# Split of embedding lookups between one-hot selection and indirect gathers, per unit of the batch, in the DLRM tower kernel

A Trainium2 kernel in raw Bass, reviewed for correctness before it was run.

## The reference

~~~python
import numpy as np
import jax
import jax.numpy as jnp
def _softmax(x, axis=-1):
    return jax.nn.softmax(x, axis=axis)
def _gelu(x):
    return jax.nn.gelu(x, approximate=True)
def _silu(x):
    return jax.nn.silu(x)
def _sigmoid(x):
    return jax.nn.sigmoid(x)
def _layernorm(x, axis=-1, eps=1e-05):
    m = jnp.mean(x, axis=axis, keepdims=True)
    v = jnp.var(x, axis=axis, keepdims=True)
    return (x - m) / jnp.sqrt(v + eps)
def _scatter_add(tgt, idx, src, axis=0):
    return tgt.at[idx].add(src)
def _segment_sum(src, seg, n):
    return jax.ops.segment_sum(src, seg, n)
kernel_name = 'mk_dlrm_tower_d1_rec_r8_87a5d5'
def setup_inputs(seed: int=0):
    np.random.seed(seed)
    _w = jnp.asarray
    def _rec_inputs():
        import jax
        import jax.numpy as jnp
        _tk = jax.random.key(seed)
        dense_ctx = jax.random.normal(jax.random.fold_in(_tk, 190), (2048, 16), jnp.float32)
        ids = jnp.stack([jax.random.randint(jax.random.fold_in(_tk, 200 + f), (2048,), 0, v, jnp.int32) for f, v in enumerate([1250, 1250, 1250, 12500, 125000, 1250, 125000, 1000, 1000, 1000, 125000, 1000, 1000, 1250, 1250, 1000, 1250, 1000, 1000, 12500, 1000, 1250, 1000, 1250, 1000, 1000, 12500, 1000, 1000, 1250, 1250, 1250])], axis=1)
        tbl_0 = 0.05 * jax.random.normal(jax.random.fold_in(_tk, 500 + 0), (1250, 64), jnp.float32)
        tbl_1 = 0.05 * jax.random.normal(jax.random.fold_in(_tk, 500 + 1), (1250, 64), jnp.float32)
        tbl_2 = 0.05 * jax.random.normal(jax.random.fold_in(_tk, 500 + 2), (1250, 64), jnp.float32)
        tbl_3 = 0.05 * jax.random.normal(jax.random.fold_in(_tk, 500 + 3), (12500, 64), jnp.float32)
        tbl_4 = 0.05 * jax.random.normal(jax.random.fold_in(_tk, 500 + 4), (125000, 64), jnp.float32)
        tbl_5 = 0.05 * jax.random.normal(jax.random.fold_in(_tk, 500 + 5), (1250, 64), jnp.float32)
        tbl_6 = 0.05 * jax.random.normal(jax.random.fold_in(_tk, 500 + 6), (125000, 64), jnp.float32)
        tbl_7 = 0.05 * jax.random.normal(jax.random.fold_in(_tk, 500 + 7), (1000, 64), jnp.float32)
        tbl_8 = 0.05 * jax.random.normal(jax.random.fold_in(_tk, 500 + 8), (1000, 64), jnp.float32)
        tbl_9 = 0.05 * jax.random.normal(jax.random.fold_in(_tk, 500 + 9), (1000, 64), jnp.float32)
        tbl_10 = 0.05 * jax.random.normal(jax.random.fold_in(_tk, 500 + 10), (125000, 64), jnp.float32)
        tbl_11 = 0.05 * jax.random.normal(jax.random.fold_in(_tk, 500 + 11), (1000, 64), jnp.float32)
        tbl_12 = 0.05 * jax.random.normal(jax.random.fold_in(_tk, 500 + 12), (1000, 64), jnp.float32)
        tbl_13 = 0.05 * jax.random.normal(jax.random.fold_in(_tk, 500 + 13), (1250, 64), jnp.float32)
        tbl_14 = 0.05 * jax.random.normal(jax.random.fold_in(_tk, 500 + 14), (1250, 64), jnp.float32)
        tbl_15 = 0.05 * jax.random.normal(jax.random.fold_in(_tk, 500 + 15), (1000, 64), jnp.float32)
        tbl_16 = 0.05 * jax.random.normal(jax.random.fold_in(_tk, 500 + 16), (1250, 64), jnp.float32)
        tbl_17 = 0.05 * jax.random.normal(jax.random.fold_in(_tk, 500 + 17), (1000, 64), jnp.float32)
        tbl_18 = 0.05 * jax.random.normal(jax.random.fold_in(_tk, 500 + 18), (1000, 64), jnp.float32)
        tbl_19 = 0.05 * jax.random.normal(jax.random.fold_in(_tk, 500 + 19), (12500, 64), jnp.float32)
        tbl_20 = 0.05 * jax.random.normal(jax.random.fold_in(_tk, 500 + 20), (1000, 64), jnp.float32)
        tbl_21 = 0.05 * jax.random.normal(jax.random.fold_in(_tk, 500 + 21), (1250, 64), jnp.float32)
        tbl_22 = 0.05 * jax.random.normal(jax.random.fold_in(_tk, 500 + 22), (1000, 64), jnp.float32)
        tbl_23 = 0.05 * jax.random.normal(jax.random.fold_in(_tk, 500 + 23), (1250, 64), jnp.float32)
        tbl_24 = 0.05 * jax.random.normal(jax.random.fold_in(_tk, 500 + 24), (1000, 64), jnp.float32)
        tbl_25 = 0.05 * jax.random.normal(jax.random.fold_in(_tk, 500 + 25), (1000, 64), jnp.float32)
        tbl_26 = 0.05 * jax.random.normal(jax.random.fold_in(_tk, 500 + 26), (12500, 64), jnp.float32)
        tbl_27 = 0.05 * jax.random.normal(jax.random.fold_in(_tk, 500 + 27), (1000, 64), jnp.float32)
        tbl_28 = 0.05 * jax.random.normal(jax.random.fold_in(_tk, 500 + 28), (1000, 64), jnp.float32)
        tbl_29 = 0.05 * jax.random.normal(jax.random.fold_in(_tk, 500 + 29), (1250, 64), jnp.float32)
        tbl_30 = 0.05 * jax.random.normal(jax.random.fold_in(_tk, 500 + 30), (1250, 64), jnp.float32)
        tbl_31 = 0.05 * jax.random.normal(jax.random.fold_in(_tk, 500 + 31), (1250, 64), jnp.float32)
        _rk = jax.random.fold_in(_tk, 7)
        W_top1 = 0.0441942 * jax.random.normal(jax.random.fold_in(_tk, 801), (512, 512), jnp.float32)
        W_top2 = 0.0441942 * jax.random.normal(jax.random.fold_in(_tk, 802), (512, 256), jnp.float32)
        W_top3 = 0.0625 * jax.random.normal(jax.random.fold_in(_tk, 803), (256, 1), jnp.float32)
        b_top1 = jnp.zeros((512,), jnp.float32)
        b_top2 = jnp.zeros((256,), jnp.float32)
        return (dense_ctx, ids, tbl_0, tbl_1, tbl_2, tbl_3, tbl_4, tbl_5, tbl_6, tbl_7, tbl_8, tbl_9, tbl_10, tbl_11, tbl_12, tbl_13, tbl_14, tbl_15, tbl_16, tbl_17, tbl_18, tbl_19, tbl_20, tbl_21, tbl_22, tbl_23, tbl_24, tbl_25, tbl_26, tbl_27, tbl_28, tbl_29, tbl_30, tbl_31, W_top1, b_top1, W_top2, b_top2, W_top3)
    dense_ctx, ids, tbl_0, tbl_1, tbl_2, tbl_3, tbl_4, tbl_5, tbl_6, tbl_7, tbl_8, tbl_9, tbl_10, tbl_11, tbl_12, tbl_13, tbl_14, tbl_15, tbl_16, tbl_17, tbl_18, tbl_19, tbl_20, tbl_21, tbl_22, tbl_23, tbl_24, tbl_25, tbl_26, tbl_27, tbl_28, tbl_29, tbl_30, tbl_31, W_top1, b_top1, W_top2, b_top2, W_top3 = _rec_inputs()
    def _L0_rec_setup():
        import jax, jax.numpy as jnp
        import numpy as np
        NUM_FIELDS = 32
        key = jax.random.key(seed)
        x = jax.random.normal(key, (2048, NUM_FIELDS, 64), dtype=jnp.float32)
        return {'x': x}
    _L0_rec_all = _L0_rec_setup()
    _L0_rec_in = {k: v for k, v in _L0_rec_all.items() if k in ()}
    del _L0_rec_all
    return {'dense_ctx': dense_ctx, 'ids': ids, 'tbl_0': tbl_0, 'tbl_1': tbl_1, 'tbl_2': tbl_2, 'tbl_3': tbl_3, 'tbl_4': tbl_4, 'tbl_5': tbl_5, 'tbl_6': tbl_6, 'tbl_7': tbl_7, 'tbl_8': tbl_8, 'tbl_9': tbl_9, 'tbl_10': tbl_10, 'tbl_11': tbl_11, 'tbl_12': tbl_12, 'tbl_13': tbl_13, 'tbl_14': tbl_14, 'tbl_15': tbl_15, 'tbl_16': tbl_16, 'tbl_17': tbl_17, 'tbl_18': tbl_18, 'tbl_19': tbl_19, 'tbl_20': tbl_20, 'tbl_21': tbl_21, 'tbl_22': tbl_22, 'tbl_23': tbl_23, 'tbl_24': tbl_24, 'tbl_25': tbl_25, 'tbl_26': tbl_26, 'tbl_27': tbl_27, 'tbl_28': tbl_28, 'tbl_29': tbl_29, 'tbl_30': tbl_30, 'tbl_31': tbl_31, 'W_top1': W_top1, 'b_top1': b_top1, 'W_top2': W_top2, 'b_top2': b_top2, 'W_top3': W_top3}
def reference(dense_ctx, ids, tbl_0, tbl_1, tbl_2, tbl_3, tbl_4, tbl_5, tbl_6, tbl_7, tbl_8, tbl_9, tbl_10, tbl_11, tbl_12, tbl_13, tbl_14, tbl_15, tbl_16, tbl_17, tbl_18, tbl_19, tbl_20, tbl_21, tbl_22, tbl_23, tbl_24, tbl_25, tbl_26, tbl_27, tbl_28, tbl_29, tbl_30, tbl_31, W_top1, b_top1, W_top2, b_top2, W_top3):
    import jax
    import jax.numpy as jnp
    def _L0_rec_ref(x):
        import jax, jax.numpy as jnp
        import numpy as np
        NUM_FIELDS = 32
        n = x.shape[1]
        gram = jnp.einsum('bnd,bmd->bnm', x, x)
        rows, cols = jnp.triu_indices(n, k=1)
        inner_product = gram[:, rows, cols][..., None]
        return inner_product
    e = jnp.stack([tbl_0[ids[:, 0]], tbl_1[ids[:, 1]], tbl_2[ids[:, 2]], tbl_3[ids[:, 3]], tbl_4[ids[:, 4]], tbl_5[ids[:, 5]], tbl_6[ids[:, 6]], tbl_7[ids[:, 7]], tbl_8[ids[:, 8]], tbl_9[ids[:, 9]], tbl_10[ids[:, 10]], tbl_11[ids[:, 11]], tbl_12[ids[:, 12]], tbl_13[ids[:, 13]], tbl_14[ids[:, 14]], tbl_15[ids[:, 15]], tbl_16[ids[:, 16]], tbl_17[ids[:, 17]], tbl_18[ids[:, 18]], tbl_19[ids[:, 19]], tbl_20[ids[:, 20]], tbl_21[ids[:, 21]], tbl_22[ids[:, 22]], tbl_23[ids[:, 23]], tbl_24[ids[:, 24]], tbl_25[ids[:, 25]], tbl_26[ids[:, 26]], tbl_27[ids[:, 27]], tbl_28[ids[:, 28]], tbl_29[ids[:, 29]], tbl_30[ids[:, 30]], tbl_31[ids[:, 31]]], axis=1)
    z = _L0_rec_ref(e)
    z = z.reshape(z.shape[0], -1)
    h = jnp.concatenate([z, dense_ctx], axis=1)
    h = jnp.maximum(h @ W_top1 + b_top1, 0.0)
    h = jnp.maximum(h @ W_top2 + b_top2, 0.0)
    y = h @ W_top3
    return y
_drawn_inputs = setup_inputs
def setup_inputs(seed=0):
    import zlib
    import numpy as np
    out = dict(_drawn_inputs(seed))
    spreads = {'b_top1': (0.0, 0.1), 'b_top2': (0.0, 0.1)}
    factors = {}
    for name, (base, spread) in spreads.items():
        noise = np.random.default_rng([zlib.crc32(name.encode()), seed]).standard_normal(out[name].shape)
        drawn = base * np.exp(spread * noise) if base else spread * noise
        out[name] = jnp.asarray(drawn.astype(out[name].dtype))
    for name, factor in factors.items():
        out[name] = (out[name] * factor).astype(out[name].dtype)
    return out
~~~

## The kernel before

This version passed the check below.

~~~python
from contextlib import ExitStack
import concourse.bass as bass
from concourse import mybir
F32 = mybir.dt.float32
F16 = mybir.dt.float16
BF16 = mybir.dt.bfloat16
I32 = mybir.dt.int32
ALU = mybir.AluOpType
ACT = mybir.ActivationFunctionType
BATCH, FIELDS, DIM, CTX = 2048, 32, 64, 16
P = 128
UNIT = 512
UNITS = BATCH // UNIT
HALF = UNIT // 2
ROUNDS = 2
KROWS = 125
PARTS = 3
SELECTED = [7, 8, 9, 11, 12, 15, 17, 18, 20, 22, 24, 25, 27, 28, 30, 31]
GATHERED = [f for f in range(FIELDS) if f not in SELECTED]
ORDER = GATHERED + SELECTED
N_SEL, N_GAT = len(SELECTED), len(GATHERED)
SHIFTED = (1, 2)
ROWS_OF = GATHERED + SELECTED[-2:]
N_ROWS = len(ROWS_OF)
ALL_PAIRS, ALL_TURNS = N_SEL // 2, N_GAT // 4 + 1
RING = 4
WIDE = 2
STAGE_SLOTS = 4
Q = 4
H1, H2 = 512, 256
J1, J2 = H1 // P, H2 // P
G_PITCH = 64
HALF_I = 8
CHUNKS = 4
LAST = UNITS - 1
PASSES = [(u, 0, UNIT) for u in range(LAST)] + [(LAST, HALF * r, HALF) for r in range(ROUNDS)]
MOVES = 3 * Q
PAIRS = [ALL_PAIRS - (u in SHIFTED) for u in range(UNITS)]
TURNS = [ALL_TURNS - (u not in SHIFTED) for u in range(UNITS)]
PAIRS_TO = [sum(PAIRS[:u]) for u in range(UNITS + 1)]
TURNS_TO = [ROUNDS * sum(TURNS[:u]) for u in range(UNITS + 1)]
def sel_no(u, g):
    return PAIRS_TO[u] + g
def gat_no(u, r, x):
    return TURNS_TO[u] + TURNS[u] * r + x
def units_with_pair(u, g):
    return sum(g < PAIRS[v] for v in range(u))
def units_with_turn(u, x):
    return sum(x < TURNS[v] for v in range(u))
def turn_slots(x):
    return slice(4 * x, min(4 * x + 4, N_ROWS))
def turn_columns(x):
    return slice(4 * x, 4 * x + 4) if 4 * x < N_GAT else slice(FIELDS - 2, FIELDS)
def emptied_no(u, r, b):
    return 2 * (ROUNDS * u + r) + b
def half_no(u, k, half):
    return 2 * (2 * PAIRS_TO[u] + k) + half
def pair_row(n, m):
    n, m = min(n, m), max(n, m)
    return n * (2 * FIELDS - 1 - n) // 2 + m - n - 1
def dlrm_tower_kernel(nc, chunks, ctx_t, ids_gat, ids_sel, tables, packed, w1, b1, w2, b2, w3, out):
    first_chunk = [sum(chunks[:k]) for k in range(N_SEL)]
    halves = [((0, c // 2), (c // 2, c)) for c in chunks]
    half_most = max(b - a for h in halves for a, b in h)
    pair_chunks = [(first_chunk[2 * g], chunks[2 * g] + chunks[2 * g + 1]) for g in range(ALL_PAIRS)]
    pair_most = max(k for _, k in pair_chunks)
    with ExitStack() as ctx:
        def sb(name, shape, dt):
            return ctx.enter_context(nc.sbuf_tensor(name, shape, dt))
        def psum(name, shape, dt):
            return ctx.enter_context(nc.psum_tensor(name, shape, dt))
        def sem(name):
            return ctx.enter_context(nc.semaphore(name))
        ident = sb("ident", [P, P], F32)
        row_ids = {c: sb(f"row_ids{c}", [P, c], F32) for c in sorted(set(chunks))}
        gat_ids = sb("gat_ids", [P, UNITS * ROUNDS * 2 * N_ROWS], I32)
        sel_ids = sb("sel_ids", [P, N_SEL * BATCH // P], I32)
        sel_f16 = sb("sel_f16", [P, N_SEL * BATCH // P], F16)
        ids_wide = sb("ids_wide", [P, N_SEL, UNIT], F16)
        tabs = sb("tabs", [P, sum(chunks), PARTS, DIM], BF16)
        onehot = sb("onehot", [P, RING, half_most, UNIT], BF16)
        rows = sb("rows", [P, ROUNDS, N_ROWS, 2, DIM], F32)
        vecs = sb("vecs", [P, HALF, FIELDS], F32)
        work = sb("work", [P, FIELDS * P + Q * UNIT], F32)
        gram_sb = work[:, 0:FIELDS * P].rearrange("p (m x) -> p m x", m=FIELDS)
        z = work[:, FIELDS * P:].rearrange("p (c x) -> p c x", c=Q)
        gram_rows = gram_sb.rearrange("p m (r h i) -> p r h m i", r=ROUNDS, h=2)
        stage = [work[:, pair_most * DIM * t:pair_most * DIM * (t + 1)].rearrange("p (k d) -> p k d", d=DIM)
                 for t in range(STAGE_SLOTS)]
        w1_sb = sb("w1_sb", [P, Q, H1], F32)
        w2_sb = sb("w2_sb", [P, J1, H2], F32)
        w3_sb = sb("w3_sb", [P, J2], F32)
        b1_sb = sb("b1_sb", [P, J1], F32)
        b2_sb = sb("b2_sb", [P, J2], F32)
        h1 = sb("h1", [P, J1, UNIT], F32)
        h2 = sb("h2", [P, J2, UNIT], F32)
        y = [sb(f"y{b}", [1, UNIT], F32) for b in range(2)]
        sel_ps = psum("sel_ps", [P, 2, 512], F32)
        gat_ps = psum("gat_ps", [P, 2, 512], F32)
        gram_ps = psum("gram_ps", [P, 2, 16, FIELDS], F32)
        tower_ps = psum("tower_ps", [P, 2, UNIT], F32)
        ids_scratch = nc.dram_tensor("ids_scratch", (UNITS, N_SEL, UNIT), F16, kind="Internal").ap()
        products = [nc.dram_tensor(f"products{u}", ((FIELDS + 1) * G_PITCH, UNIT), F32, kind="Internal").ap()
                    for u in range(UNITS)]
        gat_ids_in = [sem(f"gat_ids_in{i}") for i in range(2)]
        sel_ids_in = sem("sel_ids_in")
        sel_f16_ready = sem("sel_f16_ready")
        scratch_out = sem("scratch_out")
        wide_in = [sem(f"wide_in{w}") for w in range(N_SEL // WIDE)]
        stage_in = [sem(f"stage_in{t}") for t in range(STAGE_SLOTS)]
        w_in = sem("w_in")
        ident_zero = sem("ident_zero")
        ident_ready = sem("ident_ready")
        row_ids_ready = sem("row_ids_ready")
        hi_ready = sem("hi_ready")
        rest_ready = sem("rest_ready")
        mid_ready = sem("mid_ready")
        tabs_ready = sem("tabs_ready")
        onehot_ready = sem("onehot_ready")
        onehot_used = sem("onehot_used")
        rows_in = [[sem(f"rows_in{r}_{x}") for x in range(ALL_TURNS)] for r in range(ROUNDS)]
        sel_emptied = sem("sel_emptied")
        gat_full = sem("gat_full")
        gat_emptied = sem("gat_emptied")
        gram_full = sem("gram_full")
        gram_emptied = sem("gram_emptied")
        products_out = sem("products_out")
        z_in = [sem(f"z_in{b}") for b in range(2)]
        h1_full = sem("h1_full")
        h1_ready = sem("h1_ready")
        h2_full = sem("h2_full")
        h2_ready = sem("h2_ready")
        y_full = sem("y_full")
        y_ready = sem("y_ready")
        y_out = [sem(f"y_out{b}") for b in range(2)]
        block = ctx.enter_context(nc.Block())
        @block.sync
        def _(sp):
            def load_stage(g):
                c0, k = pair_chunks[g]
                if g >= STAGE_SLOTS:
                    sp.wait_ge(tabs_ready, g - STAGE_SLOTS + 1)
                sp.dma_start(stage[g % STAGE_SLOTS][:, 0:k, :], packed[:, c0:c0 + k, :])\
                  .then_inc(stage_in[g % STAGE_SLOTS], 16)
            def load_wide(u, w):
                last = [v for v in range(u) if w < PAIRS[v]][-1:]
                for v in last:
                    sp.wait_ge(onehot_ready, half_no(v, WIDE * w + WIDE - 1, 1) + 1)
                sp.dma_start(ids_wide[:, WIDE * w:WIDE * w + WIDE, :],
                             ids_scratch[u, WIDE * w:WIDE * w + WIDE, :].partition_broadcast(P))\
                  .then_inc(wide_in[w], 16)
            def rows_out(u, s, of, to):
                g = products[u][0:FIELDS * G_PITCH, :].rearrange("(n t) x -> n t x", t=G_PITCH)
                half = FIELDS // 2
                low, high = slice(32 * s, 32 * s + half), slice(32 * s + half, 32 * s + 32)
                sp.dma_start(g[0:half, 1:FIELDS, to], gram_sb[low, 1:FIELDS, of]).then_inc(products_out, 16)
                sp.dma_start(g[half:, half + 1:FIELDS, to], gram_sb[high, half + 1:FIELDS, of])\
                  .then_inc(products_out, 16)
                sp.dma_start(g[half:, FIELDS:FIELDS + half - 1, to], gram_sb[high, 0:half - 1, of])\
                  .then_inc(products_out, 16)
            def rows_back(v):
                u, x0, width = PASSES[v]
                at = slice(x0, x0 + width)
                if v > 0:
                    sp.wait_ge(h1_full, J1 * min(v, LAST))
                sp.dma_start(z[P - CTX:P, Q - 1, at], ctx_t[:, UNIT * u + x0:UNIT * u + x0 + width]).then_inc(z_in[v % 2], 16)
                sp.wait_ge(products_out, 16 * MOVES * (v + 1))
                for q in range(Q):
                    diagonals = products[u][q + 1:q + 1 + FIELDS * (G_PITCH + 1), at]\
                        .rearrange("(n t) x -> n t x", t=G_PITCH + 1)[:, 0:4 * Q:4, :]
                    if q < Q - 1:
                        sp.dma_start(z[32 * q:32 * q + 32, :, at], diagonals).then_inc(z_in[v % 2], 16)
                    else:
                        half = FIELDS // 2
                        sp.dma_start(z[32 * q:32 * q + 32, 0:Q - 1, at], diagonals[:, 0:Q - 1, :]).then_inc(z_in[v % 2], 16)
                        sp.dma_start(z[32 * q:32 * q + half, Q - 1, at], diagonals[0:half, Q - 1, :]).then_inc(z_in[v % 2], 16)
            def store(v):
                u, x0, width = PASSES[v]
                sp.wait_ge(y_ready, v + 1)
                sp.dma_start(out[UNIT * u + x0:UNIT * u + x0 + width, :].rearrange("s a -> a s"), y[v % 2][:, 0:width])\
                  .then_inc(y_out[v % 2], 16)
            first = ROUNDS * 2 * N_ROWS
            sp.dma_start(gat_ids[:, 0:first], ids_gat[:, 0:first]).then_inc(gat_ids_in[0], 16)
            load_stage(2)
            sp.wait_ge(sel_f16_ready, 1)
            sp.dma_start(ids_scratch.rearrange("u k x -> (u k x)").rearrange("(p x) -> p x", p=P), sel_f16[:])\
              .then_inc(scratch_out, 16)
            sp.dma_start(gat_ids[:, first:], ids_gat[:, first:]).then_inc(gat_ids_in[1], 16)
            load_stage(3)
            sp.wait_ge(scratch_out, 16)
            for w in range(N_SEL // WIDE):
                load_wide(0, w)
            for g in range(STAGE_SLOTS, ALL_PAIRS):
                load_stage(g)
            sp.dma_start(w1_sb[:], w1).then_inc(w_in, 16)
            sp.dma_start(w2_sb[:], w2).then_inc(w_in, 16)
            sp.dma_start(b1_sb[:], b1).then_inc(w_in, 16)
            sp.dma_start(b2_sb[:], b2).then_inc(w_in, 16)
            sp.dma_start(w3_sb[:], w3).then_inc(w_in, 16)
            for u in range(LAST):
                for w in range(PAIRS[u + 1]):
                    load_wide(u + 1, w)
                if u > 0:
                    store(u - 1)
                sp.wait_ge(gram_emptied, 2 * emptied_no(u + 1, 0, 0))
                for s in range(Q):
                    rows_out(u, s, slice(0, P), slice(P * s, P * s + P))
                rows_back(u)
            for r in range(ROUNDS):
                if r == 0:
                    sp.wait_ge(gram_emptied, 2 * emptied_no(LAST, 1, 0))
                else:
                    sp.wait_ge(gram_emptied, 2 * emptied_no(LAST + 1, 0, 0))
                for s in range(Q):
                    rows_out(LAST, s, slice(64 * r, 64 * r + 64), slice(HALF * r + 64 * s, HALF * r + 64 * s + 64))
                rows_back(LAST + r)
                if r == 0:
                    store(LAST - 1)
            store(LAST)
            store(LAST + 1)
            sp.wait_ge(y_out[0], 16 * 3)
            sp.wait_ge(y_out[1], 16 * 2)
        @block.gpsimd
        def _(pool):
            nc.gpsimd.memset(ident[:], 0.0).then_inc(ident_zero, 1)
            for c, t in row_ids.items():
                nc.gpsimd.iota(t[:], pattern=[[1, c]], base=0, channel_multiplier=c,
                               allow_small_or_imprecise_dtypes=True).then_inc(row_ids_ready, 1)
            pool.wait_ge(ident_zero, 1)
            nc.gpsimd.affine_select(out=ident[:], in_=ident[:], compare_op=ALU.not_equal, fill=1.0, base=0,
                                    pattern=[[-1, P]], channel_multiplier=1).then_inc(ident_ready, 1)
            def gather(u, r, x):
                for v in [v for v in range(u) if x < TURNS[v]][-1:]:
                    pool.wait_ge(gat_full, gat_no(v, r, x) + 1)
                for k in range(N_ROWS)[turn_slots(x)]:
                    for h in range(2):
                        at = ((u * ROUNDS + r) * 2 + h) * N_ROWS + k
                        nc.gpsimd.indirect_dma_start(
                            out=rows[:, r, k, h, :], out_offset=None, in_=tables[ROWS_OF[k]],
                            in_offset=bass.IndirectOffsetOnAxis(ap=gat_ids[:, at:at + 1], axis=0))\
                          .then_inc(rows_in[r][x], 16)
            for u in range(UNITS):
                if u < 2:
                    pool.wait_ge(gat_ids_in[u], 16)
                for r in range(ROUNDS):
                    for x in range(TURNS[u]):
                        gather(u, r, x)
        @block.scalar
        def _(act):
            def high(g):
                act.wait_ge(stage_in[g % STAGE_SLOTS], 16 * (g // STAGE_SLOTS + 1))
                c0, k = pair_chunks[g]
                nc.scalar.copy(tabs[:, c0:c0 + k, 0, :], stage[g % STAGE_SLOTS][:, 0:k, :]).then_inc(hi_ready, 1)
            def middle(g):
                act.wait_ge(rest_ready, g + 1)
                c0, k = pair_chunks[g]
                nc.scalar.copy(tabs[:, c0:c0 + k, 1, :], stage[g % STAGE_SLOTS][:, 0:k, :]).then_inc(mid_ready, 1)
            def selected(u, g):
                act.wait_ge(onehot_used, half_no(u, 2 * g + 1, 1) + 1)
                at = N_GAT + 2 * g
                nc.scalar.copy(vecs[:, :, at:at + 2],
                               sel_ps[:, sel_no(u, g) % 2, :].rearrange("p (f j) -> p j f", f=2))\
                  .then_inc(sel_emptied, 1)
            def gathered(u, r, x):
                n, at = gat_no(u, r, x), turn_columns(x)
                fields = at.stop - at.start
                act.wait_ge(gat_full, n + 1)
                nc.scalar.copy(vecs[:, P * r:P * r + P, at],
                               gat_ps[:, n % 2, 0:P * fields].rearrange("p (f j) -> p j f", f=fields))\
                  .then_inc(gat_emptied, 1)
            def gram(u, r, b, halves):
                if r == 0 and b == 0 and u > 0:
                    act.wait_ge(products_out, 16 * MOVES * u)
                act.wait_ge(gram_full, emptied_no(u, r, b) + 1)
                for h in halves:
                    nc.scalar.copy(gram_rows[:, r, h, :, 16 * b:16 * b + 16],
                                   gram_ps[:, h, :, :].rearrange("p i m -> p m i")).then_inc(gram_emptied, 1)
            def layer1(v, j):
                width = PASSES[v][2]
                act.wait_ge(h1_full, J1 * v + j + 1)
                nc.scalar.activation(h1[:, j, 0:width], tower_ps[:, j % 2, 0:width], ACT.Relu, bias=b1_sb[:, j:j + 1])\
                  .then_inc(h1_ready, 1)
            def layer2(v):
                width = PASSES[v][2]
                act.wait_ge(h2_full, v + 1)
                for o in range(J2):
                    nc.scalar.activation(h2[:, o, 0:width], tower_ps[:, o, 0:width], ACT.Relu, bias=b2_sb[:, o:o + 1])\
                      .then_inc(h2_ready, 1)
            def layer3(v):
                width = PASSES[v][2]
                act.wait_ge(y_full, v + 1)
                if v > 1:
                    act.wait_ge(y_out[v % 2], 16 * (v // 2))
                nc.scalar.copy(y[v % 2][:, 0:width], tower_ps[0:1, 0, 0:width]).then_inc(y_ready, 1)
            act.dma_start(sel_ids[:], ids_sel).then_inc(sel_ids_in, 16)
            for g in range(2):
                act.dma_start(stage[g][:, 0:pair_chunks[g][1], :],
                              packed[:, pair_chunks[g][0]:pair_chunks[g][0] + pair_chunks[g][1], :])\
                   .then_inc(stage_in[g], 16)
            high(0)
            high(1)
            middle(0)
            high(2)
            middle(1)
            high(3)
            middle(2)
            middle(3)
            for g in range(2):
                selected(0, g)
                high(g + 4)
                middle(g + 4)
            for u in range(UNITS):
                for g in range(2, PAIRS[u]):
                    selected(u, g)
                    if u == 0 and g + 4 < ALL_PAIRS:
                        high(g + 4)
                        middle(g + 4)
                    if g >= 4:
                        gathered(u, 0, g - 4)
                for x in range(PAIRS[u] - 4, TURNS[u]):
                    gathered(u, 0, x)
                if u == 0:
                    act.wait_ge(w_in, 16 * 5)
                else:
                    layer1(u - 1, 0)
                    layer1(u - 1, 1)
                gram(u, 0, 0, (0, 1))
                if u > 0:
                    layer1(u - 1, 2)
                    layer1(u - 1, 3)
                gram(u, 0, 1, (0, 1))
                for x in range(TURNS[u]):
                    gathered(u, 1, x)
                if u > 0:
                    layer2(u - 1)
                gram(u, 1, 0, (0, 1) if u < LAST else (0,))
                if u > 0:
                    layer3(u - 1)
                if u < LAST:
                    act.wait_ge(gram_full, emptied_no(u, 1, 1) + 1)
                    selected(u + 1, 0)
                    selected(u + 1, 1)
                else:
                    gram(u, 1, 1, (0,))
            for v in (LAST, LAST + 1):
                for j in range(J1):
                    layer1(v, j)
                layer2(v)
                layer3(v)
        @block.vector
        def _(dve):
            dve.wait_ge(sel_ids_in, 16)
            nc.vector.tensor_copy(sel_f16[:], sel_ids[:]).then_inc(sel_f16_ready, 1)
            dve.wait_ge(row_ids_ready, len(row_ids))
            def rest(g):
                dve.wait_ge(hi_ready, g + 1)
                c0, k = pair_chunks[g]
                piece = stage[g % STAGE_SLOTS][:, 0:k, :]
                nc.vector.tensor_tensor(piece, piece, tabs[:, c0:c0 + k, 0, :], ALU.subtract).then_inc(rest_ready, 1)
            def low(g):
                dve.wait_ge(mid_ready, g + 1)
                c0, k = pair_chunks[g]
                nc.vector.tensor_tensor(tabs[:, c0:c0 + k, 2, :], stage[g % STAGE_SLOTS][:, 0:k, :],
                                        tabs[:, c0:c0 + k, 1, :], ALU.subtract).then_inc(tabs_ready, 1)
            def one_hot(u, k):
                dve.wait_ge(wide_in[k // WIDE], 16 * units_with_pair(u + 1, k // 2))
                for half in range(2):
                    n = half_no(u, k, half)
                    if n >= RING:
                        dve.wait_ge(onehot_used, n - RING + 1)
                    c0, c1 = halves[k][half]
                    for c in range(c0, c1):
                        last = nc.vector.tensor_scalar(onehot[:, n % RING, c - c0, :], ids_wide[:, k, :],
                                                       row_ids[chunks[k]][:, c:c + 1], None, ALU.is_equal)
                    last.then_inc(onehot_ready, 1)
            def gram(u, r, b, halves):
                dve.wait_ge(gram_full, emptied_no(u, r, b) + 1)
                for h in halves:
                    nc.vector.tensor_copy(gram_rows[:, r, h, :, 16 * b:16 * b + 16],
                                          gram_ps[:, h, :, :].rearrange("p i m -> p m i")).then_inc(gram_emptied, 1)
            rest(0)
            low(0)
            rest(1)
            for g in range(ALL_PAIRS):
                one_hot(0, 2 * g)
                if g + 1 < ALL_PAIRS:
                    low(g + 1)
                one_hot(0, 2 * g + 1)
                if g + 2 < ALL_PAIRS:
                    rest(g + 2)
            for u in range(1, UNITS):
                for k in range(2 * PAIRS[u]):
                    one_hot(u, k)
                    if k == 5:
                        gram(u - 1, 1, 1, (0, 1))
            for b in range(2):
                gram(LAST, 1, b, (1,))
        @block.tensor
        def _(pe):
            def select(u, g):
                n = sel_no(u, g)
                if n >= 2:
                    pe.wait_ge(sel_emptied, n - 1)
                if u == 0:
                    pe.wait_ge(tabs_ready, g + 1)
                for at in range(2):
                    k = 2 * g + at
                    for half in range(2):
                        m = half_no(u, k, half)
                        pe.wait_ge(onehot_ready, m + 1)
                        c0, c1 = halves[k][half]
                        for c in range(c0, c1):
                            for part in range(PARTS):
                                for h in range(2):
                                    last = nc.tensor.matmul(
                                        sel_ps[DIM * h:DIM * h + DIM, n % 2, HALF * at:HALF * at + HALF],
                                        tabs[:, first_chunk[k] + c, part, :],
                                        onehot[:, m % RING, c - c0, HALF * h:HALF * h + HALF],
                                        start=(c == 0 and part == 0), stop=(c == chunks[k] - 1 and part == PARTS - 1),
                                        skip_group_check=True)
                        last.then_inc(onehot_used, 1)
            def turn(u, r, x):
                n = gat_no(u, r, x)
                if n >= 2:
                    pe.wait_ge(gat_emptied, n - 1)
                slots = range(N_ROWS)[turn_slots(x)]
                pe.wait_ge(rows_in[r][x], 16 * 2 * len(slots) * units_with_turn(u + 1, x))
                for at, k in enumerate(slots):
                    last = nc.tensor.transpose(gat_ps[:, n % 2, P * at:P * at + P],
                                               rows[:, r, k, :, :].rearrange("p h d -> p (h d)"), ident[:])
                last.then_inc(gat_full, 1)
            def gram(u, r, c):
                b = c // 2
                if c == 0:
                    pe.wait_ge(sel_emptied, PAIRS_TO[u + 1])
                    pe.wait_ge(gat_emptied, gat_no(u, r, TURNS[u] - 1) + 1)
                if c % 2 == 0 and emptied_no(u, r, b) > 0:
                    pe.wait_ge(gram_emptied, 2 * emptied_no(u, r, b))
                for i in range(HALF_I * (c % 2), HALF_I * (c % 2) + HALF_I):
                    for h in range(2):
                        for s in range(Q):
                            v = vecs[DIM * h:DIM * h + DIM, P * r + 32 * s + 16 * b + i, :]
                            last = nc.tensor.matmul(gram_ps[32 * s:32 * s + 32, h, i, :], v, v, start=True, stop=True,
                                                    skip_group_check=True)
                if c % 2 == 1:
                    last.then_inc(gram_full, 1)
            def layer1(v, j):
                u, x0, width = PASSES[v]
                if j == 0:
                    pe.wait_ge(z_in[v % 2], 16 * 6 * (v // 2 + 1))
                    if v > 0:
                        pe.wait_ge(y_ready, v)
                if j >= 2:
                    pe.wait_ge(h1_ready, J1 * v + j - 1)
                for c in range(Q):
                    last = nc.tensor.matmul(tower_ps[:, j % 2, 0:width], w1_sb[:, c, P * j:P * j + P],
                                            z[:, c, x0:x0 + width], start=(c == 0), stop=(c == Q - 1))
                last.then_inc(h1_full, 1)
            def layer2(v, part):
                width = PASSES[v][2]
                pe.wait_ge(h1_ready, J1 * (v + 1))
                for j in range(2 * part, 2 * part + 2):
                    for o in range(J2):
                        last = nc.tensor.matmul(tower_ps[:, o, 0:width], w2_sb[:, j, P * o:P * o + P], h1[:, j, 0:width],
                                                start=(j == 0), stop=(j == J1 - 1), skip_group_check=True)
                if part == 1:
                    last.then_inc(h2_full, 1)
            def layer3(v):
                width = PASSES[v][2]
                pe.wait_ge(h2_ready, J2 * (v + 1))
                for o in range(J2):
                    last = nc.tensor.matmul(tower_ps[0:1, 0, 0:width], w3_sb[:, o:o + 1], h2[:, o, 0:width],
                                            start=(o == 0), stop=(o == J2 - 1))
                last.then_inc(y_full, 1)
            select(0, 0)
            select(0, 1)
            pe.wait_ge(ident_ready, 1)
            for u in range(UNITS):
                for g in range(2, PAIRS[u]):
                    select(u, g)
                    if g >= 4:
                        turn(u, 0, g - 4)
                for x in range(PAIRS[u] - 4, TURNS[u]):
                    turn(u, 0, x)
                if u == 1:
                    pe.wait_ge(w_in, 16 * 5)
                for c in range(CHUNKS):
                    if u > 0:
                        layer1(u - 1, c)
                    gram(u, 0, c)
                turn(u, 1, 0)
                turn(u, 1, 1)
                if u < LAST:
                    select(u + 1, 0)
                turn(u, 1, 2)
                if u < LAST:
                    select(u + 1, 1)
                for x in range(3, TURNS[u]):
                    turn(u, 1, x)
                if u > 0:
                    layer2(u - 1, 0)
                gram(u, 1, 0)
                if u > 0:
                    layer2(u - 1, 1)
                gram(u, 1, 1)
                gram(u, 1, 2)
                if u > 0:
                    layer3(u - 1)
                gram(u, 1, 3)
            for v in (LAST, LAST + 1):
                for j in range(J1):
                    layer1(v, j)
                layer2(v, 0)
                layer2(v, 1)
                layer3(v)
_INS = ["dense_ctx", "ids"] + [f"tbl_{f}" for f in range(FIELDS)] + ["W_top1", "b_top1", "W_top2", "b_top2", "W_top3"]
def laid_out(np, inputs):
    given = {name: np.asarray(inputs[name]) for name in _INS}
    ids = given["ids"].reshape(UNITS, UNIT, FIELDS)
    ids = np.stack([(ids[u].reshape(Q, ROUNDS, 2, 32, FIELDS).transpose(2, 1, 0, 3, 4) if u < LAST else
                     ids[u].reshape(ROUNDS, Q, 2, 32, FIELDS).transpose(2, 0, 1, 3, 4)) for u in range(UNITS)])
    w1 = given["W_top1"]
    rows = np.zeros((P, Q), np.int64)
    for q in range(Q):
        for n in range(32):
            for c in range(Q):
                d = 4 * c + q + 1
                if d == 16 and n >= 16:
                    rows[32 * q + n, c] = FIELDS * (FIELDS - 1) // 2 + n - 16
                else:
                    rows[32 * q + n, c] = pair_row(ORDER[n], ORDER[(n + d) % FIELDS])
    packed = np.zeros((P, sum(given[f"tbl_{f}"].shape[0] // KROWS for f in SELECTED), DIM), np.float32)
    at = 0
    for f in SELECTED:
        c = given[f"tbl_{f}"].shape[0] // KROWS
        packed[0:KROWS, at:at + c, :] = given[f"tbl_{f}"].reshape(KROWS, c, DIM)
        at += c
    laid = {
        "ctx_t": given["dense_ctx"].T,
        "ids_gat": ids[..., ROWS_OF].transpose(3, 4, 0, 2, 1, 5).reshape(P, -1),
        "ids_sel": ids[..., SELECTED].transpose(0, 5, 1, 2, 3, 4).reshape(P, -1),
        **{f"tbl_{f}": given[f"tbl_{f}"] for f in ROWS_OF},
        "packed": packed,
        "w1": w1[rows.reshape(-1)].reshape(P, Q, H1),
        "b1": given["b_top1"].reshape(J1, P).T,
        "w2": given["W_top2"].reshape(J1, P, H2).transpose(1, 0, 2),
        "b2": given["b_top2"].reshape(J2, P).T,
        "w3": given["W_top3"].reshape(J2, P).T,
    }
    return {name: np.ascontiguousarray(a) for name, a in laid.items()}
def kernel(**inputs):
    import numpy as _np
    import concourse.bacc as _bacc
    from concourse import mybir as _mybir
    from concourse.bass_utils import run_bass_kernel_spmd as _run
    nc = _bacc.Bacc("TRN2", target_bir_lowering=False, num_devices=1)
    arrays, args = {}, {}
    for name, a in laid_out(_np, inputs).items():
        arrays[f"in_{name}_dram"] = a
        args[name] = nc.dram_tensor(f"in_{name}_dram", a.shape, _mybir.dt.from_np(a.dtype), kind="ExternalInput").ap()
    out = nc.dram_tensor("out_0_dram", (BATCH, 1), _mybir.dt.float32, kind="ExternalOutput").ap()
    tables = {f: args[f"tbl_{f}"] for f in ROWS_OF}
    chunks = [inputs[f"tbl_{f}"].shape[0] // KROWS for f in SELECTED]
    dlrm_tower_kernel(nc, chunks, args["ctx_t"], args["ids_gat"], args["ids_sel"], tables, args["packed"], args["w1"],
                      args["b1"], args["w2"], args["b2"], args["w3"], out)
    r = _run(nc, [arrays], core_ids=[0])
    return r.results[0]["out_0_dram"]
~~~

## The change

Fields 30 and 31 can be fetched either by one-hot matmuls on the tensor engine or by indirect DMA gathers followed by transposes. The earlier version gathered them only in units 1 and 2. This version lists all four units in `SHIFTED`, so every unit runs seven selected pairs and five gather turns. That takes the eighth pair's one-hot building and matmuls off the vector and tensor engines and makes the schedule the same for every unit. The derived tables `PAIRS`, `TURNS`, `PAIRS_TO` and `TURNS_TO` carry the new split to each engine.

~~~diff
--- before.py
+++ after.py
@@ -18,9 +18,9 @@
 SELECTED = [7, 8, 9, 11, 12, 15, 17, 18, 20, 22, 24, 25, 27, 28, 30, 31]
 GATHERED = [f for f in range(FIELDS) if f not in SELECTED]
 ORDER = GATHERED + SELECTED
 N_SEL, N_GAT = len(SELECTED), len(GATHERED)
-SHIFTED = (1, 2)
+SHIFTED = (0, 1, 2, 3)
 ROWS_OF = GATHERED + SELECTED[-2:]
 N_ROWS = len(ROWS_OF)
 ALL_PAIRS, ALL_TURNS = N_SEL // 2, N_GAT // 4 + 1
 RING = 4
~~~

## The check

The check is the build for the chip, then a run in the instruction-level simulator with its race detector on. The run must end, and the outputs must be finite and agree with the reference within bounds. The ways it can end:

A. it passes
B. a data race: two accesses to the same memory (SBUF, PSUM or DRAM) that nothing orders, a PSUM bank conflict among them
C. a semaphore race: a wait that different increments can meet, or an increment or clear that is not ordered with a wait and can change what the wait sees
D. deadlock or hang: instructions wait on each other for ever, whether the build finds the cycle, the simulator stops, or the run times out
E. NaN or inf turns up in an output or on the way
F. wrong values: finite, but they differ from the reference by more than the check allows
G. a read of memory that was never written or still holds another tile's data, or an access out of bounds
H. the build refuses the kernel: no space, an operand or instruction that the hardware rules do not allow, or a check of the builder such as low-precision accumulation
I. the chip stops the program with an error

## The review, before the run

With `SHIFTED = (0, 1, 2, 3)`, PAIRS goes from [8,7,7,8] to [7,7,7,7] and TURNS from [4,5,5,4] to [5,5,5,5]. PAIRS_TO becomes [0,7,14,21,28]. The risk lies in any loop that still counts unit 0 by a constant instead of by `PAIRS[0]`.

**One-hot production in unit 0 (least trusted).** The vector engine's first loop is `for g in range(ALL_PAIRS):` and calls `one_hot(0, 2 * g)` and `one_hot(0, 2 * g + 1)`. That is still eight pairs, so k = 14 and 15 are built although the tensor engine selects only g = 0..6 in unit 0.

**The ids_wide wait.** `one_hot(0, 14)` waits for `wide_in[7]` at `16 * units_with_pair(1, 7)`. The sum is `7 < PAIRS[0]`, that is 7 < 7, so the wait value is 0 and holds at once. Sync still loads that slice, because its loop is `for w in range(N_SEL // WIDE)`. The DMA write of `ids_wide[:, 14:16, :]` and the vector read of it therefore have no completion wait between them. Later stage loads on the same queue do not supply one: the Trainium skill's DMA page says a later DMA's completion does not prove that an earlier one's writes have landed. The bytes have probably arrived by then, so this is an ordering fault more than a NaN.

**The one-hot ring.** `half_no(0, 14, 0)` is 28, and the two surplus fields use n = 28..31. Their waits on `onehot_used` are 25..28. The tensor engine reaches 28 after pair 6, so nothing hangs. They then raise `onehot_ready` to 32.

Unit 1 starts at `half_no(1, 0, 0)` = 2·(2·7) = 28, the same numbers again. The tensor engine waits for `m + 1` = 29, which the surplus half has already met. The vector engine's `one_hot(1, 0)` rewrites ring slot 0 after waiting only for `onehot_used` ≥ 25. Nothing orders that write against the read of slot 0 in `select(1, 0)`.

From there `onehot_ready` runs four ahead for the rest of the kernel, which is the full depth of `RING = 4`. For m = 32 the count of 33 is met by the vector engine's n = 29, so it does not show that n = 32 was written.

**ids_wide reuse.** `load_wide(2, w)` waits for `onehot_ready` ≥ `half_no(1, 2w+1, 1) + 1`. The surplus satisfies this four halves early, so the DMA may overwrite ids that the vector engine has not read. This is a third unordered pair.

**Checked and safe:**
- Table staging: all eight pairs are still loaded and split. `high` and `middle` reach g = 7 through g = 3, inside `range(2, 7)`. Pair 7's tables are merely unused.
- `sel_emptied`: `selected` gives seven increments per unit, matching `PAIRS_TO[u + 1]`.
- Gather turns: x = 0..2 run inside the pair loop and 3..4 after it, on both scalar and tensor engines. Round 1 runs all five.
- `rows_in[r][4]`: two fields × two halves × 16 = 64 per unit, matching `16 * 2 * len(slots) * units_with_turn`.
- `rows` reuse: `gather` waits on `gat_full` of the previous unit's same turn.
- `vecs` columns: gathered 0..15 and 30..31, selected 16..29. All 32 are written in every unit.
- PSUM banks: `sel_ps` and `gat_ps` alternate with the `n - 1` waits intact.
- Gram, products and tower counts do not depend on the split. Shapes, space and host layout are unchanged, and `ids_gat` already holds fields 30 and 31 for every unit.

No wait lacks its increments, so a hang is unlikely. Without a race detector the likely result would be wrong selected embeddings, but unordered accesses come first, beginning with the last pair of unit 0. Only the vector engine increments `onehot_ready`, so the report should concern memory and not the semaphore.

Chances: A 2%, B 86%, C 3%, D 2%, E 1%, F 3%, G 1%, H 1%, I 1%.

Forecast: B.

## The result

The version failed with a data race.

~~~text
RaceCondition: Single-core race (core 0)
WRITE(onehot) without proper synchronization with prior op WRITE(onehot) which is DVE instruction #130, but this WRITE is only synchronized with DVE instructions through #129.
Prior Instruction I-1617 : DVE TensorScalarPtr wait:S[onehot_used]>=25 out=[dt.bfloat16@onehot_set:[[10240, 128], [1, 512]]] in=[dt.float16@ids_wide_set+7168:[[8192, 128], [1, 512]], dt.float32@row_ids10_set:[[10, 128], [1, 1]]] op0=AluOpType.is_equal reverse0=False op1=AluOpType.bypass reverse1=False apply_transpose=False is_tensor_scalar_addr=False is_scalar_tensor_tensor=False is_tensor_tensor_scan=False negate_second_output=False 
Current Instruction I-1643 : DVE TensorScalarPtr wait:S[onehot_used]>=25 out=[dt.bfloat16@onehot_set:[[10240, 128], [1, 512]]] in=[dt.float16@ids_wide_set:[[8192, 128], [1, 512]], dt.float32@row_ids8_set:[[8, 128], [1, 1]]] op0=AluOpType.is_equal reverse0=False op1=AluOpType.bypass reverse1=False apply_transpose=False is_tensor_scalar_addr=False is_scalar_tensor_tensor=False is_tensor_tensor_scan=False negate_second_output=False 
~~~

## The repair

A later version passed the same check. Against the failing version:

~~~diff
--- before.py
+++ after.py
@@ -38,6 +38,7 @@
 PAIRS = [ALL_PAIRS - (u in SHIFTED) for u in range(UNITS)]
 TURNS = [ALL_TURNS - (u not in SHIFTED) for u in range(UNITS)]
 PAIRS_TO = [sum(PAIRS[:u]) for u in range(UNITS + 1)]
+MOST_PAIRS = max(PAIRS)
 TURNS_TO = [ROUNDS * sum(TURNS[:u]) for u in range(UNITS + 1)]
 def sel_no(u, g):
     return PAIRS_TO[u] + g
@@ -190,7 +191,7 @@
             sp.wait_ge(scratch_out, 16)
             for w in range(N_SEL // WIDE):
                 load_wide(0, w)
-            for g in range(STAGE_SLOTS, ALL_PAIRS):
+            for g in range(STAGE_SLOTS, MOST_PAIRS):
                 load_stage(g)
             sp.dma_start(w1_sb[:], w1).then_inc(w_in, 16)
             sp.dma_start(w2_sb[:], w2).then_inc(w_in, 16)
@@ -312,7 +313,7 @@
             for u in range(UNITS):
                 for g in range(2, PAIRS[u]):
                     selected(u, g)
-                    if u == 0 and g + 4 < ALL_PAIRS:
+                    if u == 0 and g + 4 < MOST_PAIRS:
                         high(g + 4)
                         middle(g + 4)
                     if g >= 4:
@@ -381,12 +382,12 @@
             rest(0)
             low(0)
             rest(1)
-            for g in range(ALL_PAIRS):
+            for g in range(MOST_PAIRS):
                 one_hot(0, 2 * g)
-                if g + 1 < ALL_PAIRS:
+                if g + 1 < MOST_PAIRS:
                     low(g + 1)
                 one_hot(0, 2 * g + 1)
-                if g + 2 < ALL_PAIRS:
+                if g + 2 < MOST_PAIRS:
                     rest(g + 2)
             for u in range(1, UNITS):
                 for k in range(2 * PAIRS[u]):
~~~

## Which parts matter

Each of these was run through the same check:

- only the part of the repair at lines 41 to 41 (from `TURNS_TO = [ROUNDS * sum(TURNS[:u]) for u in range(UNITS + 1)]`) of the failing version: failed with a data race, as before
- the repair without its part at lines 193 to 193 (from `for g in range(STAGE_SLOTS, ALL_PAIRS):`) of the failing version: passed the check
- the repair without its part at lines 315 to 315 (from `if u == 0 and g + 4 < ALL_PAIRS:`) of the failing version: deadlocked ("DeadlockException: Deadlock detected! / simulate(): machine quiescent with 23 timeline(s) still parked — deadlock: /   core 0 I-1183: parked on SemWait { wait: SyncWait { sync_type: semaphore, id: 116, ant_name: Some("stage_in3"), wait_mode: sem_ge_imm, wait_value: Some(32), wait_reg: None }, receive_overhead_ns: 8 }")
- the repair without its part at lines 384 to 389 (from `for g in range(ALL_PAIRS):`) of the failing version: deadlocked ("DeadlockException: Deadlock detected! / simulate(): machine quiescent with 45 timeline(s) still parked — deadlock: /   core 0 I-1191: parked on SemWait { wait: SyncWait { sync_type: semaphore, id: 126, ant_name: Some("onehot_used"), wait_mode: sem_ge_imm, wait_value: Some(28), wait_reg: None }, receive_overhead_ns: 8 }")

## Why

**The fault.** With all four units in `SHIFTED`, `PAIRS` is [7,7,7,7]. The vector engine's loop for unit 0 still reads `for g in range(ALL_PAIRS):`, with `ALL_PAIRS` = 8. It calls `one_hot(0, 14)` and `one_hot(0, 15)`, which the tensor engine does not select in unit 0, because it selects only up to `PAIRS[0]` = 7 pairs.

`half_no(0, 14, 0)` is 2·14 = 28. `half_no(1, 0, 0)` is 2·(2·7) = 28 as well. The surplus field and the first field of unit 1 share a number, a ring slot (28 % 4 = 0) and a wait, `onehot_used` ≥ 25.

**The message, counted.**
- I-1617 reads `ids_wide_set+7168`; 7168 / 512 = 14, so k = 14. It uses `row_ids10` (1250 / 125 = 10 chunks).
- I-1643 reads offset 0 with `row_ids8`, so k = 0 of unit 1.
- Vector instructions, from 1: the cast is 1, and `rest(0)`, `low(0)`, `rest(1)` are 2 to 4. Each of g = 0..5 adds 18, reaching 112. In g = 6, k = 12 is 113–120, `low(7)` is 121 and k = 13 is 122–129. The first write for k = 14 is therefore #130.
- "Through #129" comes from the engine's earlier wait for n = 31, `onehot_used` ≥ 28. It covers the tensor engine's read of n = 27, whose last write is #129.

A distinct number 32 would have waited for 29, the release of n = 28. Here that release cannot come before unit 1, so two writes of slot 0 have no semaphore between them.

**The repair.** `MOST_PAIRS` is 7. The hunk at 384–389 stops the loop at k = 13, so the surplus halves and their four extra `onehot_ready` increments disappear and the numbering is unique again. That removes the cause of the race. The definition at line 41 alone leaves the race, as run.

The hunk at 315 belongs with it. Without it (193 repaired), `high(7)` stands in the scalar stream at g = 3 of unit 0 and waits for `stage_in[3]` ≥ 32. Sync's loop, which ought to supply this, ends before `load_stage(7)`, so the count stays at 16.

Without 384–389, the vector stream reaches `rest(7)` after `one_hot(0, 11)` and waits for `hi_ready` ≥ 8, but the scalar engine raises only 7. By the code, `one_hot(0, 12)` and `one_hot(0, 13)`, later in the vector stream, never run. The scalar engine's `selected(0, 6)` then parks on `onehot_used` ≥ 28, the value printed.

The hunk at 193 is not needed for the check: without it the check passes. The extra load's data is unused, but its bytes in `work` are shared with `gram_sb` and `z`, and then no engine waits on that load's own semaphore.

**Not settled.** The run stops at its first report, so the other unordered pairs (tensor reads of the ring, reloads of `ids_wide`) are not shown. The bound is `max(PAIRS)`, not `PAIRS[0]`. By the code, `SHIFTED = (0,)` would bring the surplus pair back (not run).

## On a chip

The reported pair is two writes by one in-order engine, and no page shows that pair alone doing harm. The same fault could harm a chip by the code: `onehot_ready` runs four ahead, the full ring depth, so the tensor engine's waits from unit 1 on no longer prove that a slot was rewritten, and it could read an older field's one-hot and give finite wrong values if it overtakes the vector engine. That outcome depends on timing and was not run.

## The review in hindsight

The forecast was right. The deciding step was to set `range(ALL_PAIRS)` against `PAIRS[0]` and find that `half_no` gives 28 twice; the review named the very write that was reported, `one_hot(1, 0)` after a wait for only 25. It paired that write with the tensor engine's read; the tool paired it with the surplus write to the same slot.

Two slips. It says the count of 33 is "met by the vector engine's n = 29". With 32 reached after the surplus, unit 1's n = 28 makes 33.

It also put the `ids_wide` read first and argued it with "Later stage loads on the same queue do not supply one". The run did not report that read, although I-1617 makes it. The chain was not traced: `low(7)` precedes `one_hot(0, 14)` and rests on `high(7)`, which waits for `load_stage(7)`, issued after the wide loads on the same queue. The Trainium skill's page "DMA: Bandwidth & Descriptors" says a semaphore write lands after every earlier write of its SDMA engine, and its caveat concerns a later copy on fewer engines. Both copies span 128 partitions, so the claim was too strong, though the page still names the earlier copy's own completion semaphore as the ordering to wait on. Why the checker accepted the read is not shown.

## What to carry to other kernels

When a per-unit count moves into a table, look on every engine for loops that still run to the old constant; here one loop built for unit 0 what no engine selects in that unit. Where ring numbers come from prefix sums of the table, a surplus trip reuses the next unit's numbers, so check that producer and consumer make the same trips. Change such bounds together: two of the partial repairs deadlocked because one engine still waited for the dropped pair or for steps behind it.
